# A change to a kernel

A Trainium2 kernel in raw Bass. Each change is traced through the code before it is run; then its result is given, and at the end why.

## The inputs

From the reference program:

~~~python
kernel_name = 'mk_seq_postln_d1_jaxref_r4_38a46f'
~~~

The reference program's inputs, by name, type and shape:

~~~text
L0_attn_hidden_states: float32 [2, 2048, 256]
L0_attn_Wq: float32 [256, 1024]
L0_attn_Wk: float32 [256, 128]
L0_attn_Wv: float32 [256, 128]
L0_attn_Wo: float32 [512, 256]
L0_ffn_fast_b: float32 [16, 16]
L0_ffn_w_fc: float32 [1024, 256]
L0_ffn_w_proj: float32 [256, 1024]
L0_ffn_u: float32 [1024, 16]
L0_ffn_v: float32 [16, 256]
L0_ffn_gate: float32 []
~~~

## The kernel

This version passes the check below. Parts that the changes do not touch are left out, as marked.

~~~python
from contextlib import ExitStack
import numpy as np
import concourse.bass as bass
from concourse import mybir
F32 = mybir.dt.float32
F32R = mybir.dt.float32r
ALU = mybir.AluOpType
ACT = mybir.ActivationFunctionType
AX_X = mybir.AxisListType.X
P = 128
BATCH, SEQ, HID = 2, 2048, 256
HEADS, KVH, D = 8, 2, 64
ROT = D // 4
FFN, RANK = 1024, 16
EPS = 1e-5
CHUNK = 512
NCH = SEQ // CHUNK
PAIRS = HEADS // 2
UNITS = NCH * PAIRS
STEPS = SEQ // P
HC = HID // P
KEYCH = SEQ // CHUNK
TILES = CHUNK // P
PASSES = TILES * KEYCH
JT = FFN // P
STAGES = NCH + UNITS
RING = 4
SLOTS = 4
# ... lines 29 to 32 left out
PARTS = len(RECIP_CYCLES)
AHEAD = 3
PRIME = 4
def done(n):
    return n + PRIME
# ... lines 38 to 45 left out
def first(c, p):
    return isinstance(c, int) and c == 0 and p == 0
def exists(c, p, ahead):
    return not (isinstance(c, int) and c == NCH - 1 and p + ahead >= PAIRS)
def layer_kernel(nc, x, xT, wq, wk, wv, wo, fast_bT, w_fc, w_proj, uT, v_lr, gate, tables, ident_in, out):
    ctx = ExitStack()
    with ctx:
# ... lines 53 to 56 left out
        def sem(name):
            return ctx.enter_context(nc.semaphore(name))
        wqg_sb = sb("wqg_sb", [P, HC, 2 * HEADS * D])
        wk_sb = sb("wk_sb", [P, HC, P])
        wv_sb = sb("wv_sb", [P, HC, P])
        wo_sb = sb("wo_sb", [P, PAIRS, HID])
        wfcT = sb("wfcT", [P, HC, FFN])
        wpT = sb("wpT", [P, JT, HID], F32R)
        wp_scale = sb("wp_scale", [P, HID])
        ident = sb("ident", [P, P])
        ones = sb("ones", [P, D])
        gate_sb = sb("gate_sb", [P, 1])
        xT_sb = sb("xT_sb", [P, HC, SEQ])
        kab = sb("kab", [P, 2, KVH, SEQ], F32R)
        ka = kab[:, 0, :, :]
        kb = kab[:, 1, :, :]
        v_sb = sb("v_sb", [P, STEPS, P])
        qa = sb("qa", [P, PAIRS, 2, CHUNK], F32R)
        qb = sb("qb", [P, PAIRS, 2, CHUNK], F32R)
# ... lines 76 to 78 left out
        rot_sb = sb("rot_sb", [P, 2, CHUNK])
        high_sb = sb("high_sb", [P, 2, CHUNK], F32R)
        low_sb = sb("low_sb", [P, 2, CHUNK], F32R)
        probs = sb("probs", [P, RING, 2 * CHUNK])
# ... lines 83 to 99 left out
        high = [high_sb[:, i, :] for i in range(2)] + [acc_halves[:, i, 0, :].bitcast(F32R) for i in range(2)]
        low = [low_sb[:, i, :] for i in range(2)] + [acc_halves[:, i, 1, :].bitcast(F32R) for i in range(2)]
# ... lines 102 to 115 left out
        wfc_w = og[:, 4:8, :].rearrange("p a (b c) -> p (a b) c", c=HID)
        wp_nat = og[:, 8:12, :].rearrange("p (a b) c -> p a (b c)", a=HC)
        wp_w = og[:, 12:16, :].rearrange("p (a b) c -> p a (b c)", a=HC)
        spare = oge[:, :, :].rearrange("p a n -> p (a n)")
        uT_sb = spare[0:RANK, 0:FFN]
        v_lr_sb = spare[0:RANK, FFN:FFN + HID]
        bv_sb = spare[0:RANK, FFN + HID:FFN + 2 * HID]
        fbT_sb = maxp[0:RANK, 0, 0:RANK]
        sc = ps("sc", [P, 4, CHUNK])
        trio = ps("trio", [P, 3, CHUNK])
        ob = ps("ob", [P, CHUNK])
        mx = trio[:, 0:2, :]
# ... lines 128 to 144 stand in the diff
        y_stored = sem("y_stored")
        q_ready = sem("q_ready")
        v_ready = sem("v_ready")
# ... lines 148 to 157 left out
        ffn2_ready = sem("ffn2_ready")
# ... lines 159 to 163 left out
        q_copied = sem("q_copied")
        v_copied = sem("v_copied")
        rounded = [sem(f"rounded{i}") for i in range(SLOTS)]
# ... lines 167 to 171 left out
        relu_done = sem("relu_done")
# ... lines 173 to 183 left out
        res_done = sem("res_done")
        y2_done = sem("y2_done")
        y2_summed = sem("y2_summed")
        sq_split = sem("sq_split")
        var_ready = sem("var_ready")
        x1_done = sem("x1_done")
# ... lines 190 to 195 left out
        rope_step = [sem(f"rope_step{i}") for i in range(SLOTS)]
        low_done = [sem(f"low_done{i}") for i in range(SLOTS)]
        POOL_SEMS = [w_split, sum_a, og_step, squared, *rope_step, *low_done]
# ... lines 199 to 206 stand in the diff
            return FRONT[s][2], sum(f[2] == FRONT[s][2] for f in FRONT[:s])
        def behind(p, c):
            slot = (p + 1) % 2
            return slot, sum(f[2] == slot for f in FRONT) + c * (PAIRS // 2) + p // 2
        def uses(stage, b):
            return b * per_batch[stage[0]] + stage[1]
# ... lines 213 to 219 stand in the diff
            eng.wait_ge(tables_loaded[slot], 16 * (i + 1))
            eng.tensor_tensor(raw[slot], raw[slot], table[slot][:, 0, :], ALU.mult).then_inc(rope_step[slot], 1)
        def rope_sin(eng, stage, b):
            slot = stage[0]
            eng.tensor_tensor(rot[slot], rot[slot], table[slot][:, 1, :], ALU.mult).then_inc(rope_step[slot], 1)
        def rope_add(eng, stage, b):
            slot, i = stage[0], uses(stage, b)
            eng.wait_ge(rope_step[slot], done(3 * i + 2))
            eng.tensor_tensor(raw[slot], raw[slot], rot[slot], ALU.add).then_inc(rope_step[slot], 1)
        def rope_low(eng, stage, b):
            slot, i = stage[0], uses(stage, b)
            eng.wait_ge(rounded[slot], done(i + 1))
            eng.wait_ge(placed[slot], placed_before(stage, b))
            eng.tensor_tensor(low[slot], raw[slot], high[slot].bitcast(F32), ALU.subtract).then_inc(low_done[slot], 1)
        def add_exponentials(eng, ops, b, c, p, t, hd, summed, after=None):
            n = (b * UNITS + c * PAIRS + p) * STEPS + t
            cols = slice(hd * CHUNK, (hd + 1) * CHUNK)
            if after is not None and t >= 1:
                eng.wait_ge(after, done(n + 1))
            total, part = acc[:, p % 2, cols], probs[:, t % RING, cols]
            if t == 1:
                eng.wait_ge(probs_ready, done(2 * n + hd + 1))
                eng.wait_ge(den_ready, done(b * UNITS + c * PAIRS + p - 1))
                ops.tensor_tensor(total, probs[:, (t - 1) % RING, cols], part, ALU.add).then_inc(summed, 2)
            elif t > 1:
# ... lines 245 to 251 stand in the diff
        ROTARY_ROWS = slice(0, P, 4)
        block = ctx.enter_context(nc.Block())
        @block.sync
        def _(sp):
# ... lines 256 to 274 stand in the diff
                sp.dma_start(table[slot][rows], tables[rows, bass.ds(chunk, 1), :, :].rearrange("p a b n -> p (a b) n"))\
                  .then_inc(tables_loaded[slot], 16)
            def swap_rows(stage, number, b):
                slot = stage[0]
# ... lines 279 to 297 stand in the diff
            def step(b):
                def emit(c, p, y):
# ... lines 300 to 306 stand in the diff
                        place_max(b, c, p + 1)
# ... lines 308 to 344 stand in the diff
                    if c == 0:
                        sp.wait_ge(og_step, done(2 * UNITS * (b + 1)))
# ... lines 347 to 361 stand in the diff
                        load_residual(c + 2)
            sp.wait_ge(y_stored, 16 * (BATCH * NCH + 1))
        @block.tensor
# ... lines 365 to 411 stand in the diff
                nc.tensor.matmul(banks[:, 0, :], qa[0:D, pair, 0, queries], ka[0:D, pair // 2, keys],
                                 start=True, stop=True)
                return nc.tensor.matmul(banks[:, 1, :], qa[D:P, pair, 1, queries], kb[D:P, pair // 2, keys],
                                        start=True, stop=True)
# ... lines 416 to 423 stand in the diff
                pe.wait_ge(max8_done, done(b * UNITS + c * PAIRS + p + 1))
                nc.tensor.transpose(bank[0:2 * TILES, 0:P], max8[:, :], ident[:, :]).then_inc(mt_ready, 1)
            def scores(b, c, p, t, side_free=None):
# ... lines 427 to 432 stand in the diff
                for hd in range(2):
                    if t % 2 == 0 and hd == 1 and side_free is not None:
# ... lines 435 to 437 left out
                    bank = score_bank(t, hd)
# ... lines 439 to 532 left out
            def ffn_down(n, hidden_tiles):
                for j in hidden_tiles:
                    if j == 0:
                        pe.wait_ge(y2_done, done(n * TILES))
                    pe.wait_ge(sq_split, done(n * JT + j + 1))
                    for i in range(TILES):
                        bank = (ob if i < 2 else misc)[:, (i % 2) * HID:(i % 2 + 1) * HID]
                        for part in (sq_high, sq_low):
                            mm = nc.tensor.matmul(bank, part[:, j, i * P:(i + 1) * P], wpT[:, j, :],
                                                  start=(j == 0 and part is sq_high and i % 2 == 0),
# ... lines 543 to 589 stand in the diff
                denominators(b, NCH - 1, PAIRS - 1, misc)
# ... lines 591 to 596 left out
                for c in range(NCH):
# ... lines 598 to 603 left out
                        output_projection(first_n + c + 2, c + 2)
# ... lines 605 to 646 stand in the diff
                act.wait_ge(og_step, done(2 * unit))
                nc.scalar.copy(o_sb, ob[:, :]).then_inc(o_copied, 1)
            def exponential(b, c, p, t):
                n = (b * UNITS + c * PAIRS + p) * STEPS + t
                for hd in range(2):
                    act.wait_ge(scores_ready, done(2 * n + hd + 1))
# ... lines 653 to 656 left out
                    nc.scalar.activation(probs[:, t % RING, hd * CHUNK:(hd + 1) * CHUNK], score_bank(t, hd), ACT.Exp,
                                         scale=float(D) ** -0.5).then_inc(probs_ready, 1)
            def step(b):
                def emit(c, p, y):
# ... lines 661 to 664 left out
                    exponential(b, c, p, 2 * y + 1)
# ... lines 666 to 672 stand in the diff
                        nc.scalar.activation(e_sb, side, ACT.Exp, scale=-1.0)
                        nc.scalar.copy(g_sb, side).then_inc(gate_copied, 1)
# ... lines 675 to 688 left out
            def relu(n, j):
                act.wait_ge(sq_split, done(n * JT + j + 1 - len(relu_ring)))
                act.wait_ge(ffn1_ready, done(n * JT + j + 1))
                nc.scalar.activation(relu_ring[j % 4], mx[:, j % 2, :], ACT.Relu).then_inc(relu_done, 1)
            def round_square(n, j):
                if j == 0:
# ... lines 695 to 722 stand in the diff
                    h, cols = q // 2, slice(q % 2 * CHUNK, (q % 2 + 1) * CHUNK)
                    nc.scalar.copy(w_high[:, h, cols], wfcT[:, h, cols]).then_inc(w_rounded, 1)
# ... lines 725 to 727 left out
                for c in range(NCH):
# ... lines 729 to 737 left out
                    if c + 1 < NCH:
# ... lines 739 to 744 stand in the diff
            for s in POOL_SEMS:
                pool.sem_inc(s, PRIME)
# ... lines 747 to 756 left out
            def step(b):
                def emit(c, p, y):
# ... lines 759 to 768 left out
                    if y == 6 and not first(c, p):
                        gated(b, c, p - 1)
# ... lines 771 to 785 stand in the diff
                    pool.wait_ge(w_rounded, done(4 * b + q + 1))
                    nc.gpsimd.tensor_tensor(w_low[:, h, cols], wfcT[:, h, cols], w_high[:, h, cols].bitcast(F32),
# ... lines 788 to 790 left out
                with pool.Fori(0, NCH) as c:
                    n = b * NCH + c
                    for j in range(JT):
                        pool.wait_ge(relu_done, done(n * JT + j + 1))
                        square = relu_ring[j % 4]
                        nc.gpsimd.tensor_tensor(square, square, square, ALU.mult).then_inc(squared, 1)
        @block.vector
# ... lines 798 to 808 stand in the diff
                ins.then_inc(ln_chain, 1)
                dve.wait_ge(ln_chain, done(chain[0]))
            full, half, neg = scales[:, 0, :], scales[:, 1, :], scales[:, 2, :]
# ... lines 812 to 826 left out
            for j in range(JT):
                last = above_less_below(wfc_w[:, j, :], wfc_nat[:, j, :], j)
            link(last)
            dve.wait_ge(setup_pe, 2)
            for j in range(JT):
                last = nc.vector.scalar_tensor_tensor(
# ... lines 833 to 839 stand in the diff
                nc.vector.tensor_scalar(wp_scale[:, h * P:(h + 1) * P], ident[:, :],
                                        full[:, JT + h:JT + h + 1], None, ALU.mult)
            link(last)
            for h in range(HC):
                last = above_less_below(wp_w[:, h, :], wp_nat[:, h, :], JT + h)
            last.then_inc(setup_dve, 1)
# ... lines 846 to 860 left out
            def copy_max(b, c, p, bank):
                unit = b * UNITS + c * PAIRS + p
                dve.wait_ge(mt_ready, done(unit + 1))
                dve.wait_ge(m_placed, 16 * (unit + 1))
                nc.vector.tensor_scalar(mrow[:, :], bank[0:2 * TILES, 0:P], -1.0, None, ALU.mult)\
                  .then_inc(m_copied, 1)
# ... lines 867 to 946 left out
            def split_x1(n):
                dve.wait_ge(ffn1_ready, done(n * JT))
                for h in range(HC):
                    dve.wait_ge(x1t_copied, done(n * HC + h + 1))
                    nc.vector.tensor_tensor(x1_low[:, h, :], sc[:, h, :], x1_high[:, h, :].bitcast(F32),
                                            ALU.subtract).then_inc(x1t_split, 1)
            def split_square(n, j):
# ... lines 954 to 981 stand in the diff
                    reciprocal(b, NCH - 1, PAIRS - 1, q)
# ... lines 983 to 1001 left out
def raw_words(ap):
    return ap.bitcast(F32)
def head_order():
    half, rest = ROT // 2, list(range(ROT, D))
# ... lines 1006 to 1040 left out
~~~

## The check

Each version is built for the chip and then run in the instruction-level simulator with its race detector on. The run must end, and the outputs must be finite and agree with the reference within bounds. A version can fail by a data race, a semaphore race, a deadlock, NaN or inf, wrong values, a read of memory that it has not written, or a refusal by the build. The simulator fills memory that was never written with NaN and refuses most reads of bytes that still belong to an earlier tile.

## Change 1, to the kernel above

~~~diff
--- before.py
+++ after.py
@@ -128,17 +128,22 @@
         side = trio[:, 1, :]
         misc = trio[:, 2, :]
         wfc_loaded = sem("wfc_loaded")
-        ffn_loaded = sem("ffn_loaded")
+        wp_loaded = sem("wp_loaded")
+        small_loaded = sem("small_loaded")
+        k_loaded = sem("k_loaded")
+        q_loaded = sem("q_loaded")
         weights_loaded = sem("weights_loaded")
         setup_pe = sem("setup_pe")
         setup_act = sem("setup_act")
         setup_dve = sem("setup_dve")
         ones_set = sem("ones_set")
         kb_cleared = sem("kb_cleared")
+        late_cleared = sem("late_cleared")
         rot_cleared = sem("rot_cleared")
-        xT_loaded = sem("xT_loaded")
+        x_loaded = [sem(f"x_loaded{i}") for i in range(NCH)]
         tables_loaded = [sem(f"tables_loaded{i}") for i in range(SLOTS)]
         rot_placed = [sem(f"rot_placed{i}") for i in range(SLOTS)]
+        early = [sem(f"early{i}") for i in range(SLOTS)]
         placed = [sem(f"placed{i}") for i in range(SLOTS)]
         m_placed = sem("m_placed")
         xres_loaded = sem("xres_loaded")
@@ -199,8 +204,7 @@
         x_tiles = x.rearrange("(n i p) c -> p n i c", p=P, i=TILES)
         out_tiles = out.rearrange("(n i p) c -> p n i c", p=P, i=TILES)
         xT_v = xT.rearrange("(h p) t -> p h t", p=P)
-        FRONT = [("q", 0, 0, "dve"), ("k", 0, 1, "dve"), ("k", 1, 2, "pool"), ("k", 2, 3, "pool"),
-                 ("k", 3, 0, "pool"), ("q", 1, 1, "pool"), ("q", 2, 0, "pool")]
+        FRONT = [("k", 0, 0), ("q", 0, 1), ("k", 1, 2), ("k", 2, 3), ("k", 3, 0), ("q", 1, 1), ("q", 2, 0)]
         PRO = len(FRONT)
         per_batch = [sum(f[2] == slot for f in FRONT) + (UNITS - AHEAD + slot) // 2 * (slot < 2) for slot in range(SLOTS)]
         def front(s):
@@ -213,7 +217,30 @@
         def placed_before(stage, b, more=0):
             slot, local = stage
             local = local + more
-            return 96 * (1 + local + b * per_batch[slot])
+            return 64 * (1 + local + b * per_batch[slot])
+        def early_before(stage, b, more=0):
+            return 32 * (1 + stage[1] + more + b * per_batch[stage[0]])
+        def unit_stage(c, p):
+            if first(c, p):
+                return front(1)
+            return behind(p - AHEAD, c)
+        def k_early(n):
+            keys = slice(n * CHUNK, (n + 1) * CHUNK)
+            return [(high, 0, ka[0:D, 0, keys]), (high, 0, kb[D:P, 0, keys])]
+        def k_rest(n):
+            keys = slice(n * CHUNK, (n + 1) * CHUNK)
+            return [(low, 0, ka[D:P, 0, keys]), (high, 1, ka[0:D, 1, keys]),
+                    (low, 1, ka[D:P, 1, keys]), (high, 1, kb[D:P, 1, keys])]
+        def q_early(pair):
+            return [(high, 0, qa[0:D, pair, 0, :]), (high, 1, qa[D:P, pair, 1, :])]
+        def q_rest(pair):
+            return [(high, 0, qa[D:P, pair, 0, :]), (low, 0, qb[D:P, pair, 0, :]),
+                    (high, 1, qa[0:D, pair, 1, :]), (low, 1, qb[D:P, pair, 1, :])]
+        def place_early(eng, stage, b, targets):
+            slot = stage[0]
+            eng.wait_ge(rounded[slot], done(uses(stage, b) + 1))
+            for part, hd, dst in targets:
+                eng.dma_start(raw_words(dst), raw_words(part[slot][hd * D:(hd + 1) * D])).then_inc(early[slot], 16)
         def rope_cos(eng, stage, b):
             slot, i = stage[0], uses(stage, b)
             eng.wait_ge(rot_placed[slot], 32 * (i + 1))
@@ -245,7 +272,8 @@
                 eng.wait_ge(probs_ready, done(2 * n + hd + 1))
                 eng.wait_ge(summed, done(n))
                 ops.tensor_tensor(total, total, part, ALU.add).then_inc(summed, 1)
-        FRONT_BANKS = [misc, ob[:, :]]
+        FRONT_BANKS = [trio[:, 0, :], trio[:, 1, :], misc, ob[:, :], trio[:, 0, :], ob[:, :], trio[:, 0, :]]
+        V_BANKS = [trio[:, 1, :], misc]
         MAX_PAIRS = [sc[:, 0:2, :], sc[:, 2:4, :]]
         def score_bank(k, hd):
             return trio[:, (2 * (k % 2) + hd) % 3, :]
@@ -256,19 +284,17 @@
             sp.sem_inc(m_placed, 16)
             sp.sem_inc(y_stored, 16)
             for slot in range(SLOTS):
-                sp.sem_inc(placed[slot], 96)
+                sp.sem_inc(early[slot], 32)
+                sp.sem_inc(placed[slot], 64)
+            wq_v = wq.rearrange("(h p) n -> p h n", p=P)
+            def load_x(b, n):
+                cols = slice(n * CHUNK, (n + 1) * CHUNK)
+                sp.dma_start(xT_sb[:, :, cols], xT_v[:, :, b * SEQ + n * CHUNK:b * SEQ + (n + 1) * CHUNK])\
+                  .then_inc(x_loaded[n], 16)
+            sp.dma_start(wk_sb[:, :, :], wk.rearrange("(h p) n -> p h n", p=P)).then_inc(k_loaded, 16)
+            load_x(0, 0)
             sp.dma_start(wfc_nat, w_fc.rearrange("(j p) c -> p j c", p=P)).then_inc(wfc_loaded, 16)
-            for dst, src in (
-                    (fbT_sb, fast_bT), (v_lr_sb, v_lr), (gate_sb[:, :], gate), (uT_sb, uT), (ident[:, :], ident_in),
-                    (wp_nat, w_proj.rearrange("(h p) j -> p h j", p=P))):
-                sp.dma_start(dst, src).then_inc(ffn_loaded, 16)
-            sp.dma_start(xT_sb[:, :, :], xT_v[:, :, 0:SEQ]).then_inc(xT_loaded, 16)
-            for dst, src in (
-                    (wqg_sb[:, :, :], wq.rearrange("(h p) n -> p h n", p=P)),
-                    (wk_sb[:, :, :], wk.rearrange("(h p) n -> p h n", p=P)),
-                    (wv_sb[:, :, :], wv.rearrange("(h p) n -> p h n", p=P)),
-                    (wo_sb[:, :, :], wo.rearrange("(h p) n -> p h n", p=P))):
-                sp.dma_start(dst, src).then_inc(weights_loaded, 16)
+            sp.dma_start(wqg_sb[:, :, 0:P], wq_v[:, :, 0:P]).then_inc(q_loaded, 16)
             def load_tables(stage, b, chunk, rows=slice(None)):
                 slot = stage[0]
                 sp.wait_ge(low_done[slot], done(uses(stage, b)))
@@ -279,19 +305,12 @@
                 sp.wait_ge(q_copied, done(b * STAGES + number + 1))
                 for to, frm in ((0, 4), (4, 0)):
                     sp.dma_start(rot[slot][to::8], raw[slot][frm::8]).then_inc(rot_placed[slot], 16)
-            def place(stage, b, targets):
+            def place_rest(stage, b, targets):
                 slot = stage[0]
                 sp.wait_ge(low_done[slot], done(uses(stage, b) + 1))
                 for part, hd, dst in targets:
                     src = raw_words(part[slot][hd * D:(hd + 1) * D])
                     sp.dma_start(raw_words(dst), src).then_inc(placed[slot], 16)
-            def k_targets(n):
-                keys = slice(n * CHUNK, (n + 1) * CHUNK)
-                return [t for g in range(KVH) for t in (
-                    (high, g, ka[0:D, g, keys]), (low, g, ka[D:P, g, keys]), (high, g, kb[D:P, g, keys]))]
-            def q_targets(slot):
-                return [t for hd in range(2) for t in (
-                    (high, hd, qa[0:D, slot, hd, :]), (high, hd, qa[D:P, slot, hd, :]), (low, hd, qb[D:P, slot, hd, :]))]
             def place_max(b, c, p):
                 sp.wait_ge(m_copied, done(b * UNITS + c * PAIRS + p + 1))
                 sp.dma_start(raw_words(qb[0:1, p % PAIRS, :, :]), raw_words(mrow[:, :])).then_inc(m_placed, 16)
@@ -300,7 +319,8 @@
                     if y == 1 and has_q(c, p):
                         load_tables(behind(p, c), b, c + (p + AHEAD) // PAIRS, ROTARY_ROWS)
                     if y == 2 and behind_exists(c, p):
-                        place(behind(p - 1, c), b, q_targets((p - 1 + AHEAD) % PAIRS))
+                        place_early(sp, behind(p - 1, c), b, q_early((p - 1 + AHEAD) % PAIRS))
+                        place_rest(behind(p - 1, c), b, q_rest((p - 1 + AHEAD) % PAIRS))
                     if y == 2 and has_q(c, p):
                         swap_rows(behind(p, c), PRO + c * PAIRS + p, b)
                     if y == 6 and exists(c, p, 1):
@@ -308,37 +328,47 @@
                 return emit
             for slot in range(2):
                 load_tables((slot, 0), 0, 0)
-            with sp.Fori(0, BATCH) as b:
-                sp.wait_ge(ones_set, 4)
-                sp.wait_ge(y2_summed, done(b * NCH))
-                def front_tables(s):
-                    load_tables(front(s), b, FRONT[s][1] if FRONT[s][0] == "k" else 0,
-                                ROTARY_ROWS if FRONT[s][2] < 2 else slice(None))
-                def front_swap(s):
-                    swap_rows(front(s), s, b)
-                def front_place(s):
-                    what, n = FRONT[s][0:2]
-                    place(front(s), b, k_targets(n) if what == "k" else q_targets(n))
-                front_swap(0)
-                front_swap(1)
-                front_tables(2)
-                front_swap(2)
-                front_tables(3)
-                front_swap(3)
-                front_place(0)
-                front_place(1)
-                front_tables(4)
-                front_swap(4)
-                front_tables(5)
-                front_place(2)
-                front_swap(5)
-                front_place(3)
-                front_place(4)
-                front_tables(6)
-                front_swap(6)
-                front_place(5)
-                front_place(6)
+            for n in range(1, NCH):
+                load_x(0, n)
+            sp.dma_start(wqg_sb[:, :, P:2 * HEADS * D], wq_v[:, :, P:2 * HEADS * D]).then_inc(weights_loaded, 16)
+            def front_tables(s, b):
+                load_tables(front(s), b, FRONT[s][1] if FRONT[s][0] == "k" else 0,
+                            ROTARY_ROWS if FRONT[s][2] < 2 else slice(None))
+            def front_swap(s, b):
+                swap_rows(front(s), s, b)
+            def front_rest(s, b):
+                what, n = FRONT[s][0:2]
+                place_rest(front(s), b, k_rest(n) if what == "k" else q_rest(n))
+            def front_begin(b):
+                if b == 0:
+                    sp.wait_ge(rot_cleared, 1)
+                else:
+                    sp.wait_ge(x1_done, done(b * NCH * TILES))
+                    sp.wait_ge(res_done, done(b * NCH * TILES))
+                front_tables(2, b)
+                front_swap(0, b)
+                front_swap(1, b)
+                front_tables(3, b)
+                sp.wait_ge(late_cleared, b + 1)
+                front_swap(2, b)
+                front_swap(3, b)
+            front_begin(0)
+            for b in range(BATCH):
+                front_tables(4, b)
+                front_swap(4, b)
+                front_rest(0, b)
+                front_tables(5, b)
+                front_rest(1, b)
+                front_swap(5, b)
+                front_rest(2, b)
+                front_rest(3, b)
+                front_rest(4, b)
+                front_tables(6, b)
+                front_swap(6, b)
+                sp.wait_ge(ones_set, 3)
                 place_max(b, 0, 0)
+                front_rest(5, b)
+                front_rest(6, b)
                 attention_cycles(sp, step(b))
                 def load_residual(c):
                     n = b * NCH + c
@@ -347,15 +377,18 @@
                     sp.wait_ge(res_done, done(n * TILES))
                     sp.dma_start(xres, x_tiles[:, n, :, :]).then_inc(xres_loaded, 16)
                 load_residual(0)
-                with sp.If(b < BATCH - 1):
+                if b < BATCH - 1:
                     sp.wait_ge(gate_ready, done((b + 1) * UNITS))
-                    sp.dma_start(xT_sb[:, :, :], xT_v[:, :, SEQ:2 * SEQ]).then_inc(xT_loaded, 16)
+                    for n in range(NCH):
+                        load_x(b + 1, n)
                     for slot in range(2):
                         sp.dma_start(table[slot][ROTARY_ROWS], tables[ROTARY_ROWS, 0, :, :])\
                           .then_inc(tables_loaded[slot], 16)
                 load_residual(1)
                 for c in range(NCH):
                     n = b * NCH + c
+                    if c == NCH - 1 and b < BATCH - 1:
+                        front_begin(b + 1)
                     sp.wait_ge(post_done, done(n + 1))
                     sp.dma_start(out_tiles[:, n, :, :], yout).then_inc(y_stored, 16)
                     if c + 2 < NCH:
@@ -365,47 +398,66 @@
         def _(pe):
             for s in PE_SEMS:
                 pe.sem_inc(s, PRIME)
-            pe.wait_ge(ffn_loaded, 16 * 6)
-            nc.tensor.matmul(misc[0:RANK, 0:HID], fbT_sb, v_lr_sb, start=True, stop=True).then_inc(setup_pe, 1)
-            pe.wait_ge(setup_act, 1)
-            for j in range(JT):
-                mm = nc.tensor.matmul(sc[:, j // 2, (j % 2) * HID:(j % 2 + 1) * HID],
-                                      uT_sb[:, j * P:(j + 1) * P], bv_sb, start=True, stop=True)
-            mm.then_inc(setup_pe, 1)
-            pe.wait_ge(setup_dve, 1)
-            banks = [mx[:, 0, :], mx[:, 1, :], ob[:, :], misc]
-            for h in range(HC):
+            def setup_low_rank():
+                pe.wait_ge(small_loaded, 16 * 5)
+                nc.tensor.matmul(misc[0:RANK, 0:HID], fbT_sb, v_lr_sb, start=True, stop=True).then_inc(setup_pe, 1)
+                pe.wait_ge(setup_act, 1)
                 for j in range(JT):
-                    tr = nc.tensor.transpose(banks[2 * h + j // 4][:, (j % 4) * P:(j % 4 + 1) * P],
-                                             wfc_w[:, j, h * P:(h + 1) * P], ident[:, :])
-            tr.then_inc(setup_pe, 1)
-            pe.wait_ge(setup_dve, 2)
-            for j in range(JT):
+                    mm = nc.tensor.matmul(sc[:, j // 2, (j % 2) * HID:(j % 2 + 1) * HID],
+                                          uT_sb[:, j * P:(j + 1) * P], bv_sb, start=True, stop=True)
+                mm.then_inc(setup_pe, 1)
+            def setup_wfc_transposes():
+                pe.wait_ge(setup_dve, 1)
                 for h in range(HC):
-                    tr = nc.tensor.transpose(sc[:, j // 2, (j % 2) * HID + h * P:(j % 2) * HID + (h + 1) * P],
-                                             wp_w[:, h, j * P:(j + 1) * P], ident[:, :])
-            pe.wait_ge(setup_act, 2)
-            pe.wait_ge(ones_set, 4)
-            for i in range(2):
-                mm = nc.tensor.matmul(misc[i * D:(i + 1) * D, 0:HID], ones[:, :], wp_scale[:, :],
-                                      start=True, stop=True)
-            mm.then_inc(setup_pe, 1)
-            pe.wait_ge(setup_act, 3)
+                    for j in range(JT):
+                        tr = nc.tensor.transpose(sc[:, 2 * h + j // 4, (j % 4) * P:(j % 4 + 1) * P],
+                                                 wfc_w[:, j, h * P:(h + 1) * P], ident[:, :])
+                tr.then_inc(setup_pe, 1)
+            def setup_wp_transposes(half):
+                if half == 0:
+                    pe.wait_ge(setup_dve, 2)
+                    pe.wait_ge(q_copied, done(3))
+                else:
+                    pe.wait_ge(setup_act, 3)
+                for j in range(half * JT // 2, (half + 1) * JT // 2):
+                    for h in range(HC):
+                        at = (j % 2) * HID + h * P
+                        tr = nc.tensor.transpose(V_BANKS[j // 2 % 2][:, at:at + P],
+                                                 wp_w[:, h, j * P:(j + 1) * P], ident[:, :])
+                tr.then_inc(setup_pe, 1)
+            def setup_scale_row():
+                pe.wait_ge(setup_act, 4)
+                for i in range(2):
+                    mm = nc.tensor.matmul(misc[i * D:(i + 1) * D, 0:HID], ones[:, :], wp_scale[:, :],
+                                          start=True, stop=True)
+                mm.then_inc(setup_pe, 1)
             def project(w, col, chunk, semaphore, bank):
                 for h in range(HC):
                     mm = nc.tensor.matmul(bank, w[:, h, col:col + P],
                                           xT_sb[:, h, bass.ds(chunk * CHUNK, CHUNK)],
                                           start=(h == 0), stop=(h == HC - 1))
                 mm.then_inc(semaphore, 1)
-            def v_group(g, b):
-                if g >= 2:
+            def v_half(i, b):
+                g = i // 2
+                if i == 0:
+                    pe.wait_ge(weights_loaded, 16 * 3)
+                    pe.wait_ge(q_copied, done(b * STAGES + 2))
+                    if b == 0:
+                        pe.wait_ge(setup_act, 4)
+                if i == 2:
+                    pe.wait_ge(q_copied, done(b * STAGES + 3))
+                    if b == 0:
+                        pe.wait_ge(setup_act, 5)
+                if i >= 4 and i % 2 == 0:
                     pe.wait_ge(v_copied, done(b * TILES + g - 1))
-                for i in range(TILES):
-                    tile = g * TILES + i
+                for k in range(i % 2 * 2, i % 2 * 2 + 2):
+                    tile = g * TILES + k
                     for h in range(HC):
-                        mm = nc.tensor.matmul(mx[:, g % 2, i * P:(i + 1) * P], xT_sb[:, h, tile * P:(tile + 1) * P],
+                        mm = nc.tensor.matmul(V_BANKS[g % 2][:, k * P:(k + 1) * P],
+                                              xT_sb[:, h, tile * P:(tile + 1) * P],
                                               wv_sb[:, h, :], start=(h == 0), stop=(h == HC - 1))
-                mm.then_inc(v_ready, 1)
+                if i % 2:
+                    mm.then_inc(v_ready, 1)
             def pass_of_two_heads(banks, pair, j):
                 queries = slice(j % TILES * P, (j % TILES + 1) * P)
                 keys = slice(j // TILES * CHUNK, (j // TILES + 1) * CHUNK)
@@ -416,8 +468,8 @@
             def row_max(b, c, p, j):
                 unit = b * UNITS + c * PAIRS + p
                 if j == 0 and not first(c, p):
-                    stage = behind(p - AHEAD, c)
-                    pe.wait_ge(placed[stage[0]], placed_before(stage, b, 1))
+                    stage = unit_stage(c, p)
+                    pe.wait_ge(early[stage[0]], early_before(stage, b, 1))
                 pe.wait_ge(maxed, done(unit * PASSES + j - 1))
                 pass_of_two_heads(MAX_PAIRS[j % 2], p % PAIRS, j).then_inc(max_ready, 1)
             def max_transpose(b, c, p, bank):
@@ -427,6 +479,8 @@
                 n = (b * UNITS + c * PAIRS + p) * STEPS + t
                 keys, kv = slice(t * P, (t + 1) * P), p % PAIRS // 2
                 if t == 0:
+                    stage = unit_stage(c, p)
+                    pe.wait_ge(placed[stage[0]], placed_before(stage, b, 1))
                     pe.wait_ge(m_placed, 16 * (b * UNITS + c * PAIRS + p + 2))
                 if t % 2 == 0:
                     pe.wait_ge(probs_ready, done(2 * n))
@@ -543,47 +597,91 @@
                                                   stop=(j == JT - 1 and part is sq_low and i % 2 == 1))
                         if j == JT - 1 and i % 2:
                             mm.then_inc(ffn2_ready, 1)
-            with pe.Fori(0, BATCH) as b:
-                pe.wait_ge(xT_loaded, 16 * (b + 1))
-                pe.wait_ge(y2_done, done(b * NCH * TILES))
-                pe.wait_ge(weights_loaded, 16 * 4)
-                def front_project(s):
-                    what, n = FRONT[s][0:2]
-                    if s >= 2:
-                        pe.wait_ge(q_copied, done(b * STAGES + s - 1))
-                    if what == "k":
-                        project(wk_sb, 0, n, q_ready, FRONT_BANKS[s % 2])
+            def front_project(s, b):
+                what, n = FRONT[s][0:2]
+                if s == 0 and b >= 1:
+                    pe.wait_ge(relu_done, done(b * NCH * JT))
+                if s == 2 and b >= 1:
+                    pe.wait_ge(y2_done, done(b * NCH * TILES))
+                if s >= 4:
+                    pe.wait_ge(q_copied, done(b * STAGES + (0, 0, 0, 0, 1, 4, 5)[s]))
+                if what == "k":
+                    pe.wait_ge(x_loaded[n], 16 * (b + 1))
+                    pe.wait_ge(k_loaded, 16)
+                    project(wk_sb, 0, n, q_ready, FRONT_BANKS[s])
+                else:
+                    if n == 0:
+                        pe.wait_ge(q_loaded, 16)
                     else:
-                        project(wqg_sb, n * P, 0, q_ready, FRONT_BANKS[s % 2])
+                        pe.wait_ge(weights_loaded, 16 * 3)
+                    project(wqg_sb, n * P, 0, q_ready, FRONT_BANKS[s])
+            for b in range(BATCH):
+                if b == 0:
+                    front_project(0, b)
+                    front_project(1, b)
+                    setup_low_rank()
+                front_project(2, b)
+                front_project(3, b)
+                if b == 0:
+                    setup_wfc_transposes()
+                front_project(4, b)
+                if b == 0:
+                    pe.wait_ge(setup_act, 2)
                 def front_pair(p, i):
                     pe.wait_ge(maxed, done((b * UNITS + p) * PASSES + (i - 1 if p or i else 0)))
                     pass_of_two_heads(MAX_PAIRS[i % 2], p, i).then_inc(max_ready, 1)
-                def front_maxima(n):
-                    s = [f[0:2] for f in FRONT].index(("k", n))
-                    if n == 0:
-                        pe.wait_ge(placed[0], placed_before(front(0), b, 1))
-                    pe.wait_ge(placed[FRONT[s][2]], placed_before(front(s), b, 1))
-                    for i in range(TILES * n, TILES * (n + 1)):
-                        front_pair(0, i)
-                for s in range(PRO - 1):
-                    front_project(s)
-                v_group(0, b)
-                v_group(1, b)
+                def front_maxima(i):
+                    if i == 0:
+                        pe.wait_ge(early[1], early_before(front(1), b, 1))
+                    if i % TILES == 0:
+                        stage = front([f[0:2] for f in FRONT].index(("k", i // TILES)))
+                        pe.wait_ge(early[stage[0]], early_before(stage, b, 1))
+                    front_pair(0, i)
+                    front_pair(0, i + 1)
                 front_maxima(0)
-                v_group(2, b)
-                front_maxima(1)
-                v_group(3, b)
-                front_project(PRO - 1)
+                if b == 0:
+                    setup_wp_transposes(0)
+                else:
+                    v_half(0, b)
                 front_maxima(2)
-                front_maxima(3)
+                if b == 0:
+                    setup_wp_transposes(1)
+                else:
+                    v_half(1, b)
+                front_maxima(4)
+                if b == 0:
+                    setup_scale_row()
+                    v_half(0, b)
+                else:
+                    v_half(2, b)
+                front_maxima(6)
+                v_half(1 if b == 0 else 3, b)
+                front_maxima(8)
+                front_project(5, b)
+                front_maxima(10)
+                v_half(2 if b == 0 else 4, b)
+                front_maxima(12)
+                v_half(3 if b == 0 else 5, b)
+                front_maxima(14)
+                v_half(4 if b == 0 else 6, b)
                 stage = front(5)
-                pe.wait_ge(placed[stage[0]], placed_before(stage, b, 1))
+                pe.wait_ge(early[stage[0]], early_before(stage, b, 1))
                 for i in range(2):
                     front_pair(1, i)
-                pe.wait_ge(q_copied, done(b * STAGES + PRO))
-                max_transpose(b, 0, 0, misc)
+                pe.wait_ge(q_copied, done(b * STAGES + 6))
+                max_transpose(b, 0, 0, ob[:, :])
                 for i in range(2, LEAD):
                     front_pair(1, i)
+                if b == 0:
+                    v_half(5, b)
+                    v_half(6, b)
+                v_half(7, b)
+                front_project(6, b)
+                for slot in range(SLOTS):
+                    stage = front([0, 1, 2, 3][slot]) if slot else front(4)
+                    pe.wait_ge(placed[slot], placed_before(stage, b, 1))
+                pe.wait_ge(ones_set, 3)
+                pe.wait_ge(q_copied, done(b * STAGES + PRO))
                 pe.wait_ge(v_copied, done((b + 1) * TILES))
                 attention_cycles(pe, step(b))
                 pe.wait_ge(gate_copied, done((b + 1) * UNITS))
@@ -605,42 +703,55 @@
                     ffn_down(first_n + c, range(JT - 2))
                     if c + 1 < NCH:
                         x1_transposes(first_n + c + 1, x1s[(c + 1) % 2], (first_n + min(c + 3, NCH)) * HC)
+                    if c == NCH - 1 and b < BATCH - 1:
+                        front_project(0, b + 1)
+                        front_project(1, b + 1)
                     ffn_down(first_n + c, range(JT - 2, JT))
         @block.scalar
         def _(act):
             for s in ACT_SEMS:
                 act.sem_inc(s, PRIME)
-            act.wait_ge(setup_pe, 1)
-            nc.scalar.activation(bv_sb, misc[0:RANK, 0:HID], ACT.Copy, scale=gate_sb[0:RANK, 0:1]).then_inc(setup_act, 1)
-            act.wait_ge(setup_pe, 3)
-            for h in range(HC):
-                for q, bank in enumerate(([mx[:, 0, :], mx[:, 1, :]], [ob[:, :], misc])[h]):
-                    last = nc.scalar.copy(wfcT[:, h, q * CHUNK:(q + 1) * CHUNK], bank)
-            last.then_inc(setup_act, 1)
-            act.wait_ge(setup_pe, 4)
-            for q in range(4):
-                nc.scalar.copy(wpT[:, 2 * q:2 * q + 2, :], sc[:, q, :].rearrange("p (a c) -> p a c", a=2))
-            last = nc.scalar.copy(wp_scale[:, :], misc[:, 0:HID])
-            last.then_inc(setup_act, 1)
-            def copy_stage(stage, number, b, in_front=False):
+            act.dma_start(fbT_sb, fast_bT).then_inc(small_loaded, 16)
+            for dst, src in ((v_lr_sb, v_lr), (gate_sb[:, :], gate), (uT_sb, uT), (ident[:, :], ident_in)):
+                act.dma_start(dst, src).then_inc(small_loaded, 16)
+            act.dma_start(wp_nat, w_proj.rearrange("(h p) j -> p h j", p=P)).then_inc(wp_loaded, 16)
+            act.dma_start(wv_sb[:, :, :], wv.rearrange("(h p) n -> p h n", p=P)).then_inc(weights_loaded, 16)
+            act.dma_start(wo_sb[:, :, :], wo.rearrange("(h p) n -> p h n", p=P)).then_inc(weights_loaded, 16)
+            def setup_gate():
+                act.wait_ge(small_loaded, 16 * 5)
+                act.wait_ge(setup_pe, 1)
+                nc.scalar.activation(bv_sb, misc[0:RANK, 0:HID], ACT.Copy, scale=gate_sb[0:RANK, 0:1])\
+                  .then_inc(setup_act, 1)
+            def setup_wfc_copies():
+                act.wait_ge(setup_pe, 3)
+                for h in range(HC):
+                    for q in range(2):
+                        last = nc.scalar.copy(wfcT[:, h, q * CHUNK:(q + 1) * CHUNK], sc[:, 2 * h + q, :])
+                last.then_inc(setup_act, 1)
+            def setup_wp_copies(half):
+                act.wait_ge(setup_pe, 4 + half)
+                for q in range(2):
+                    j = 4 * half + 2 * q
+                    last = nc.scalar.copy(wpT[:, j:j + 2, :], V_BANKS[q].rearrange("p (a c) -> p a c", a=2))
+                last.then_inc(setup_act, 1)
+            def setup_scale_copy():
+                act.wait_ge(setup_pe, 6)
+                nc.scalar.copy(wp_scale[:, :], misc[:, 0:HID]).then_inc(setup_act, 1)
+            def copy_stage(stage, number, b, bank):
                 slot = stage[0]
-                if slot >= 2:
-                    act.wait_ge(rot_cleared, b + 1)
                 act.wait_ge(q_ready, done(b * STAGES + number + 1))
                 act.wait_ge(low_done[slot], done(uses(stage, b)))
-                bank = FRONT_BANKS[number % 2] if in_front else side
                 nc.scalar.copy(raw[slot], bank).then_inc(q_copied, 1)
             def round_stage(stage, b):
                 slot = stage[0]
-                if slot >= 2:
-                    act.wait_ge(y_stored, 16 * (NCH * b + 1))
                 act.wait_ge(rope_step[slot], done(3 * uses(stage, b) + 3))
+                act.wait_ge(early[slot], early_before(stage, b))
                 act.wait_ge(placed[slot], placed_before(stage, b))
                 nc.scalar.copy(high[slot], raw[slot]).then_inc(rounded[slot], 1)
             def copy_v(g, b):
                 act.wait_ge(v_ready, done(b * TILES + g + 1))
                 nc.scalar.copy(v_sb[:, g * TILES:(g + 1) * TILES, :],
-                               mx[:, g % 2, :].rearrange("p (a c) -> p a c", a=TILES)).then_inc(v_copied, 1)
+                               V_BANKS[g % 2].rearrange("p (a c) -> p a c", a=TILES)).then_inc(v_copied, 1)
             def copy_o(b, c, p):
                 unit = b * UNITS + c * PAIRS + p
                 act.wait_ge(pv_done, done((unit + 1) * STEPS))
@@ -666,7 +777,7 @@
                     if y == 0 and behind_exists(c, p):
                         round_stage(behind(p - 1, c), b)
                     if y == 2 and has_q(c, p):
-                        copy_stage(behind(p, c), PRO + c * PAIRS + p, b)
+                        copy_stage(behind(p, c), PRO + c * PAIRS + p, b, side)
                     if y == 7:
                         act.wait_ge(gate_ready, done(unit + 1))
                         act.wait_ge(og_step, done(2 * unit))
@@ -695,28 +806,56 @@
                     act.wait_ge(ffn2_ready, done(2 * n))
                 act.wait_ge(squared, done(n * JT + j + 1))
                 nc.scalar.copy(sq_high[:, j, :], relu_ring[j % 4]).then_inc(sq_rounded, 1)
-            with act.Fori(0, BATCH) as b:
-                act.wait_ge(y2_summed, done(b * NCH))
-                def front_copy(s):
-                    copy_stage(front(s), s, b, True)
-                def front_round(s):
-                    round_stage(front(s), b)
-                for s in range(SLOTS):
-                    front_copy(s)
-                front_round(0)
-                front_copy(4)
-                front_round(1)
-                copy_v(0, b)
-                copy_v(1, b)
-                front_copy(5)
-                front_round(2)
-                front_round(3)
-                front_round(4)
-                copy_v(2, b)
-                front_copy(6)
+            def front_copy(s, b):
+                if b >= 1 and s == 0:
+                    act.wait_ge(sq_split, done(b * NCH * JT))
+                if b >= 1 and s == 2:
+                    act.wait_ge(y2_summed, done(b * NCH - 1))
+                copy_stage(front(s), s, b, FRONT_BANKS[s])
+            def front_round(s, b):
+                what, n = FRONT[s][0:2]
+                if b >= 1 and s == 1:
+                    act.wait_ge(ffn2_ready, done(2 * b * NCH))
+                if b >= 1 and s == 2:
+                    act.wait_ge(res_done, done(b * NCH * TILES))
+                if s == 3:
+                    act.wait_ge(y_stored, 16 * (NCH * b + 1))
+                round_stage(front(s), b)
+                place_early(act, front(s), b, k_early(n) if what == "k" else q_early(n))
+            for b in range(BATCH):
+                if b == 0:
+                    front_copy(0, b)
+                    front_copy(1, b)
+                    setup_gate()
+                front_copy(2, b)
+                front_copy(3, b)
+                front_round(0, b)
+                if b == 0:
+                    setup_wfc_copies()
+                front_round(1, b)
+                if b == 0:
+                    setup_wp_copies(0)
+                front_copy(4, b)
+                if b == 0:
+                    setup_wp_copies(1)
+                    setup_scale_copy()
+                else:
+                    copy_v(0, b)
+                front_round(2, b)
+                if b >= 1:
+                    copy_v(1, b)
+                front_round(3, b)
+                copy_v(0 if b == 0 else 2, b)
+                front_copy(5, b)
+                front_round(4, b)
+                if b == 0:
+                    copy_v(1, b)
+                front_round(5, b)
+                if b == 0:
+                    copy_v(2, b)
+                front_copy(6, b)
                 copy_v(3, b)
-                front_round(5)
-                front_round(6)
+                front_round(6, b)
                 attention_cycles(act, step(b))
                 copy_o(b, NCH - 1, PAIRS - 1)
                 for q in range(4):
@@ -739,6 +878,9 @@
                         deviation(2 * n + 1)
                     if c + 2 < NCH:
                         copy_attention(n + 2)
+                if b < BATCH - 1:
+                    front_copy(0, b + 1)
+                    front_copy(1, b + 1)
                 deviation(2 * (b + 1) * NCH - 1)
         @block.gpsimd
         def _(pool):
@@ -771,15 +913,34 @@
                     if y == 7 and has_q(c, p):
                         rope_add(nc.gpsimd, behind(p, c), b)
                 return emit
+            nc.gpsimd.memset(kb[0:D, :, :].bitcast(F32), 0.0).then_inc(kb_cleared, 1)
             nc.gpsimd.memset(qb[0:D, :, :, :].bitcast(F32), 0.0).then_inc(ones_set, 1)
-            with pool.Fori(0, BATCH) as b:
-                pool.wait_ge(y_stored, 16 * (NCH * b + 1))
-                for s in range(PRO):
-                    if FRONT[s][3] == "pool":
-                        rope_cos(nc.gpsimd, front(s), b)
-                        rope_sin(nc.gpsimd, front(s), b)
-                        rope_add(nc.gpsimd, front(s), b)
-                        rope_low(nc.gpsimd, front(s), b)
+            pool.wait_ge(kb_cleared, 1)
+            nc.gpsimd.memset(kb[0:1, :, :].bitcast(F32), 1.0).then_inc(ones_set, 1)
+            def front_rope(s, b):
+                rope_cos(nc.gpsimd, front(s), b)
+                rope_sin(nc.gpsimd, front(s), b)
+                rope_add(nc.gpsimd, front(s), b)
+            def front_low(s, b):
+                rope_low(nc.gpsimd, front(s), b)
+            for b in range(BATCH):
+                front_rope(0, b)
+                if b >= 1:
+                    pool.wait_ge(y2_summed, done(b * NCH))
+                    nc.gpsimd.memset(probs[:, 3, :], 0.0).then_inc(late_cleared, 1)
+                front_rope(1, b)
+                front_rope(2, b)
+                front_low(0, b)
+                front_rope(3, b)
+                front_low(1, b)
+                front_rope(4, b)
+                front_low(2, b)
+                front_low(3, b)
+                front_rope(5, b)
+                front_low(4, b)
+                front_low(5, b)
+                front_rope(6, b)
+                front_low(6, b)
                 attention_cycles(pool, step(b))
                 for q in range(4):
                     h, cols = q // 2, slice(q % 2 * CHUNK, (q % 2 + 1) * CHUNK)
@@ -798,11 +959,9 @@
         def _(dve):
             for s in DVE_SEMS:
                 dve.sem_inc(s, PRIME)
-            nc.vector.memset(kb[0:D, :, :].bitcast(F32), 0.0).then_inc(kb_cleared, 1)
-            dve.wait_ge(kb_cleared, 1)
-            nc.vector.memset(kb[0:1, :, :].bitcast(F32), 1.0).then_inc(ones_set, 1)
-            nc.vector.memset(rot_sb[:, :, :], 0.0).then_inc(ones_set, 1)
+            nc.vector.memset(rot_sb[:, :, :], 0.0).then_inc(rot_cleared, 1)
             nc.vector.memset(ones[:, :], 1.0).then_inc(ones_set, 1)
+            nc.vector.memset(probs[:, 3, :], 0.0).then_inc(late_cleared, 1)
             chain = [0]
             def link(ins):
                 chain[0] += 1
@@ -833,7 +992,8 @@
                     out=wfc_w[:, j, :], in0=wfc_w[:, j, :], scalar=full[:, j:j + 1],
                     in1=sc[:, j // 2, (j % 2) * HID:(j % 2 + 1) * HID], op0=ALU.mult, op1=ALU.add)
             last.then_inc(setup_dve, 1)
-            dve.wait_ge(ffn_loaded, 16 * 6)
+            dve.wait_ge(wp_loaded, 16)
+            dve.wait_ge(small_loaded, 16 * 5)
             thresholds(slice(JT, JT + HC), wp_nat, FFN)
             for h in range(HC):
                 last = below(wp_w[:, h, :], wp_nat[:, h, :], JT + h)
@@ -954,28 +1114,19 @@
                 dve.wait_ge(sq_rounded, done(n * JT + j + 1))
                 nc.vector.tensor_tensor(sq_low[:, j, :], relu_ring[j % 4], sq_high[:, j, :].bitcast(F32),
                                         ALU.subtract).then_inc(sq_split, 1)
-            with dve.Fori(0, BATCH) as b:
-                nc.vector.memset(probs[:, 3, :], 0.0).then_inc(rot_cleared, 1)
+            for b in range(BATCH):
                 def front_reduce(p, i):
                     if i == 0:
                         dve.wait_ge(max8_done, done(b * UNITS + p - 1))
                     dve.wait_ge(max_ready, done((b * UNITS + p) * PASSES + i + 1))
                     nc.vector.tensor_reduce(two_columns(p, i), MAX_PAIRS[i % 2], AX_X, ALU.max).then_inc(maxed, 1)
-                for s in range(PRO):
-                    if FRONT[s][3] == "dve":
-                        rope_cos(nc.vector, front(s), b)
-                        rope_sin(nc.vector, front(s), b)
-                        rope_add(nc.vector, front(s), b)
-                        if FRONT[s][2] >= 2:
-                            dve.wait_ge(y_stored, 16 * (NCH * b + 1))
-                        rope_low(nc.vector, front(s), b)
                 for i in range(PASSES):
                     front_reduce(0, i)
                 final_max(b, 0, 0)
                 for i in range(LEAD):
                     front_reduce(1, i)
                     if i == 0:
-                        copy_max(b, 0, 0, misc)
+                        copy_max(b, 0, 0, ob[:, :])
                 attention_cycles(dve, step(b))
                 fold_denominator(b, NCH - 1, PAIRS - 1, misc)
                 for q in range(PARTS):
~~~

### Trace

1. Hunks in order.
 - Semaphores: `ffn_loaded` and `xT_loaded` are split into `wp_loaded`, `small_loaded`, `k_loaded`, `q_loaded` and `x_loaded[n]`. `late_cleared` and `early[slot]` are new.
 - `FRONT` becomes seven triples: k0 slot 0, q0 slot 1, k1 slot 2, k2 slot 3, k3 slot 0, q1 slot 1, q2 slot 0. `placed` now counts 64 per stage and `early` 32.
 - Placement is split into `place_early` and `place_rest`. Bank lists become `FRONT_BANKS` and `V_BANKS` (trio 1, misc).
 - SP: loads are reordered, `front_begin` is added, and the batch loop is a Python loop.
 - PE: setup becomes five functions interleaved with projections, maxima and `v_half`.
 - ACT: issues small loads and early placements; setup copies are interleaved with `front_copy` and `front_round`.
 - Pool: takes both kb memsets and all front RoPE work.
 - DVE: keeps memsets of `rot_sb`, `ones` and `probs[:, 3, :]`, its setup, and the maxima.

2. Load counts. `small_loaded` gets five DMAs on ACT, and the waits are `16 * 5`. `weights_loaded` gets wv and wo from ACT and the rest of wqg from SP, giving 48 against `16 * 3`. `wp_loaded`, `k_loaded` and `q_loaded` get one each. Every wait takes the full total, which the Trainium skill's DMA page requires before data counts as landed. These agree.

3. `ones_set`: Pool increments after the qb memset and after the kb row, DVE after `ones`, so 3. Waits are `ones_set, 3`. `rot_cleared` reaches 1 and SP waits for 1. `late_cleared` reaches 1 in batch 0 and 2 after Pool's memset of `probs[:, 3, :]`; SP waits `b + 1`. Does the kb memset collide with early placement? The memset takes rows 0:D and `k_early` writes `kb[D:P, ...]`, so the rows are disjoint.

4. Stage increments. `k_early` and `q_early` have 2 entries, 32. `k_rest` and `q_rest` have 4, 64. The primes are 32 and 64. For front(2) = (2, 0), `early_before(..., 0, 1)` = 32 * (1 + 0 + 1) = 64: the prime plus that stage's own two DMAs.

5. PSUM banks in the front. Misc is used by low rank, whose reader is awaited by `setup_act, 1`, then by project 2. The wp transposes wait `q_copied, done(3)`, which covers stages 1 and 2. Stage 4 reuses trio 0 after `q_copied` 1, stage 5 reuses ob after 4, stage 6 reuses trio 0 after 5. `setup_act, 2` precedes the maxima in sc. The first max transpose into ob waits copy number 6, stage 5. No bank conflict shows here.

6. Setup counters. `setup_pe`: low rank gives 1 and 2, wfc transposes 3, wp half 0 gives 4, half 1 gives 5, scale row 6. `setup_act`: gate 1, wfc 2, wp half 0 gives 3, half 1 gives 4, scale copy 5. Is `setup_pe` primed through `PE_SEMS`? That list is left out, but every wait on it uses a bare number, unlike the primed ones with `done(...)`; the former code waited for 1 to 4 this way, which a prime of 4 would make empty. Counting starts at 0.

7. Now the order in batch 0, as one queue against another. The question is whether each wait's producer is reached.
 PE: project 0, project 1, low rank, project 2, project 3, wfc transposes, project 4, wait `setup_act, 2`, maxima(0), wp(0), maxima(2), wp(1), maxima(4), scale row, `v_half(0)`.
 ACT: copy 0, copy 1, gate, copy 2, copy 3, round 0, wfc copies, round 1, wp copies(0), copy 4, wp copies(1), scale copy, round 2, round 3.

8. First trips. Gate needs `setup_pe` 1, from low rank. Copies 2 and 3 follow PE projects 2 and 3. Round 0 needs Pool's rope 0, whose inputs come from SP's swap 0 and table loads. Wfc copies need `setup_pe` 3; PE gets there once DVE gives `setup_dve` 1. Round 1 places q0 early, so maxima(0) proceeds: it waits `early[1]` and `early[0]` at 64. Pairs 0 and 1 run, then wp(0) sets `setup_pe` to 4, wp copies(0) set `setup_act` to 3, pairs 2 and 3 run, wp(1) sets `setup_pe` to 5. Copy 4 and wp copies(1) pass, and `setup_act` is 4.

9. Middle trip. ACT next runs `setup_scale_copy`: `act.wait_ge(setup_pe, 6)`. The value is 5. The sixth increment is `mm.then_inc(setup_pe, 1)` in `setup_scale_row`, which PE issues after `front_maxima(4)`.

10. Can PE pass `front_maxima(4)`? `TILES` = 512 // 128 = 4, so `if i % TILES == 0` holds at i = 4. The stage is `front([...].index(("k", 1)))` = front(2), slot 2, and `pe.wait_ge(early[stage[0]], early_before(stage, b, 1))` asks `early[2]` for 64. It holds 32 from SP's prime.

11. Who could raise `early[2]` further? `place_early` is called by SP for `behind` stages only, whose slot is `(p + 1) % 2`, so 0 or 1. The other caller is ACT's `front_round`. For slot 2 that is `front_round(2, b)`, which ACT reaches only after `setup_scale_copy()`. So PE waits for ACT's round 2, ACT waits for PE's scale row, and each stands later in the other's stream.

12. Could either instruction overtake its wait? The only reordering the Trainium skill's TensorE page gives PE is pulling LDWEIGHTS ahead of matmuls; matmuls keep program order, so the scale-row matmul and its increment stay behind the wait. ACT's queue is strict FIFO there, and the DMA triggers of round 2 follow the blocked copy. The cycle depends on no timing.

13. Other places. Batch 1 skips the setup calls, so this cycle is absent there. At the end of batch 0, `front_begin(1)` precedes the last output store; its swaps need ACT copies 0 to 3 of batch 1, which need PE projections and `y2_summed` 3, and in the front only `front_round(3)` needs the last store, after copy 3. That ordering closes. `front_round(2)` there waits `res_done` rather than `y_stored`; whether that covers the acc alias rests on left-out lines.

14. Weighing. The wait cycle among `setup_pe` 6 and `early[2]` 64 is met in batch 0 on every schedule, before attention and before any output. Possible alias races in batch 1 would come later and are never reached. The forecast is a deadlock.

Verdict before the run: it deadlocks (chance of passing: 3 in 100).

### Result

The version deadlocked.

~~~text
DeadlockException: Deadlock detected!
simulate(): machine quiescent with 18 timeline(s) still parked — deadlock:
  core 0 I-10309: parked on SemWait { wait: SyncWait { sync_type: semaphore, id: 156, ant_name: Some("rounded2"), wait_mode: sem_ge_imm, wait_value: Some(5), wait_reg: None }, receive_overhead_ns: 8 }
  core 0 I-110: parked on SemWait { wait: SyncWait { sync_type: semaphore, id: 152, ant_name: Some("q_copied"), wait_mode: sem_ge_imm, wait_value: Some(10), wait_reg: None }, receive_overhead_ns: 0 }
  core 0 I-12797: parked on SemWait { wait: SyncWait { sync_type: semaphore, id: 138, ant_name: Some("max_ready"), wait_mode: sem_ge_imm, wait_value: Some(9), wait_reg: None }, receive_overhead_ns: 7 }
  core 0 I-593: parked on SemWait { wait: SyncWait { sync_type: semaphore, id: 127, ant_name: Some("early2"), wait_mode: sem_ge_imm, wait_value: Some(64), wait_reg: None }, receive_overhead_ns: 12 }
[cut]
~~~

## Trying a fix

Steps 9 to 11 found it: PE's `early2` wait for 64 needs `front_round(2)`, behind `setup_scale_copy`; `rounded2` 5 and `max_ready` 9 wait downstream. The list is cut. Scale copy must follow round 2. Batch 1 repeats the slip: `copy_v(2)` precedes `front_round(4)`, but `v_half(5)` follows `front_maxima(12)`.

~~~diff
--- before.py
+++ after.py
@@ -839,16 +839,17 @@
                 if b == 0:
                     setup_wp_copies(1)
-                    setup_scale_copy()
                 else:
                     copy_v(0, b)
                 front_round(2, b)
-                if b >= 1:
+                if b == 0:
+                    setup_scale_copy()
+                else:
                     copy_v(1, b)
                 front_round(3, b)
-                copy_v(0 if b == 0 else 2, b)
+                if b == 0:
+                    copy_v(0, b)
                 front_copy(5, b)
                 front_round(4, b)
-                if b == 0:
-                    copy_v(1, b)
+                copy_v(1 if b == 0 else 2, b)
                 front_round(5, b)
                 if b == 0:
~~~

Round 2 now releases `front_maxima(4)`, so PE reaches the scale row and `setup_pe` becomes 6. In batch 1 round 4 releases `front_maxima(12)` before ACT waits for V group 2. No count changes: `v_half(2)` still waits for `setup_act` 5 before reusing misc, and `v_half(6)` needs only the copy of group 1. The risk left is an alias race at the batch boundary, resting on left-out lines. Chance of passing: 70 in 100.

The patched version passed the check.

The pass confirms that no wait cycle is left in either batch on the simulator; it was not run on a chip. The patch cures the fault and keeps the change, giving up only the scale copy's place ahead of round 2 and, in batch 1, the place of `copy_v(2, b)` ahead of copy 5 and round 4. The batch 1 hunk was not tested alone. "Scale copy must follow round 2" is too strong: `setup_scale_row()` before `front_maxima(4)` would also break the batch 0 cycle, since its `setup_act` 4 comes earlier.

## Why change 1 failed

The rule: on two in-order queues, a wait may not stand ahead of an instruction that its own producer needs first. Before the change all setup preceded the batch loop on both queues, and ACT took `copy_v(2, b)` after round 4, with its product issued before `front_maxima(2)`. The new order broke both. A chip would hang too: the Trainium skill's page on debugging hangs lists unsatisfiable semaphore waits as a cause.

The trace in hindsight. The forecast was right, and by the true cause: steps 9 to 11 decided it.

Step 1 is false in "setup becomes five functions": the PE code defines four, called five times because the wp transposes run in two halves. Step 1 also misnames a source: `k_loaded` and `q_loaded` take over loads (wk and the first columns of wq) that `weights_loaded` used to count, not loads of `ffn_loaded` or `xT_loaded`.

Step 13 rightly says this cycle is absent in batch 1, but misses the other one there, through `copy_v(2, b)`, `front_maxima(12)` and `front_round(4, b)`. Its alias doubt rested on left-out lines; the patched version ran through batch 1 with the race detector on and none was reported. Step 6 inferred the content of an unprinted list from the bare waits.

To carry over. When work is reordered on in-order queues, check for each semaphore wait that its producer does not stand behind an instruction that needs the waiter's later output. Repeat this for every branch of the batch index.
